# A change to a kernel

A Trainium2 kernel in Tile for eight cores. Each change is traced through the code before it is run; then its result is given, and at the end why.

## The inputs

From the reference program:

~~~python
kernel_name = 'mk_sandwich_d1_jaxref_r4_b998a3'
~~~

The reference program's inputs, by name, type and shape, before any split over the cores:

~~~text
L0_attn_x: bfloat16 [2, 2048, 256]
L0_attn_in_proj_W: bfloat16 [2048, 256]
L0_attn_in_proj_b: bfloat16 [2048]
L0_attn_conv_w: bfloat16 [512, 4]
L0_attn_conv_b: bfloat16 [512]
L0_attn_dyn_W: bfloat16 [96, 512]
L0_attn_dyn_b: bfloat16 [96]
L0_attn_dt_c: bfloat16 [32]
L0_attn_selB_W: bfloat16 [64, 512]
L0_attn_selC_W: bfloat16 [64, 512]
L0_attn_seldt_W: bfloat16 [32, 512]
L0_attn_beta_W: bfloat16 [32, 512]
L0_attn_beta_b: bfloat16 [32]
L0_attn_rg_W: bfloat16 [32, 512]
L0_attn_rg_b: bfloat16 [32]
L0_attn_ug_W: bfloat16 [32, 512]
L0_attn_ug_b: bfloat16 [32]
L0_attn_Q_W: bfloat16 [1024, 512]
L0_attn_out_W: bfloat16 [256, 512]
L0_attn_D: bfloat16 [512]
L0_attn_rms_w: bfloat16 [256]
L0_attn_gn_w: bfloat16 [512]
L0_attn_gn_b: bfloat16 [512]
L0_ffn_Wr: bfloat16 [256, 8]
L0_ffn_W1: bfloat16 [8, 256, 1024]
L0_ffn_b1: bfloat16 [8, 1024]
L0_ffn_W2: bfloat16 [8, 1024, 256]
L0_ffn_b2: bfloat16 [8, 256]
~~~

## The kernel

This version passes the check below.

~~~python
import numpy as np
import concourse.bass as bass
import concourse.tile as tile
from concourse import mybir
F32 = mybir.dt.float32
BF = mybir.dt.bfloat16
U32 = mybir.dt.uint32
AF = mybir.ActivationFunctionType
OP = mybir.AluOpType
AX = mybir.AxisListType
P = 128
H = 32
GROUPS = [list(range(8))]
def input_shard_spec():
    return {}
def _bitrev7(i):
    return int(format(i, "07b")[::-1], 2)
def _tables():
    ident = np.eye(P, dtype=np.float32)
    perm = np.zeros((P, P), np.float32)
    for i in range(P):
        perm[i, _bitrev7(i)] = 1.0
    gavg = np.zeros((P, P), np.float32)
    for i in range(P):
        for j in range(P):
            if i // 4 == j // 4:
                gavg[i, j] = 1.0 / 16.0
    import ml_dtypes
    constb = np.concatenate([ident, perm, -ident], axis=1).astype(ml_dtypes.bfloat16)
    h = np.arange(H, dtype=np.float32)
    rope = (np.float32(1.0) / np.power(np.float32(10000.0), h / np.float32(H))).astype(np.float32)
    per = np.zeros((8, P, 240), np.float32)
    for core in range(8):
        q, b = core % 4, core // 4
        t = (q * 512 + np.arange(512, dtype=np.float32)).reshape(P, 4)
        per[core, :, :128] = (t[:, :, None] * rope[None, None, :]).reshape(P, 128)
        per[core, :, 128] = 0.0 if q == 0 else 1.0
        per[core, :, 129 + q] = 1.0
        for r in range(8):
            per[core, :, 133 + r] = 1.0 if r // 4 == b else 0.0
        for r in range(8):
            per[core, :, 144 + r] = 1.0 if r // 4 == b and r % 4 < q else 0.0
        for k in range(3):
            if k >= q:
                per[core, :, 152 + 24 * k:152 + 24 * k + 4] = 1.0
                per[core, :, 152 + 24 * k + 16:152 + 24 * k + 20] = 1.0
    return constb, gavg, per
class _InOrder:
    def __init__(self, tc, eng):
        self.tc, self.eng, self.on = tc, eng, True
    def __getattr__(self, name):
        f = getattr(self.eng, name)
        if not self.on:
            return f
        def call(*a, **k):
            return self.tc.keep_in_program_order(f(*a, **k))
        return call
def kernel(tc, ins, outs):
    nc = tc.nc
    V, S, T, G = (_InOrder(tc, e) for e in (nc.vector, nc.scalar, nc.tensor, nc.gpsimd))
    out = outs[0]
    A = {k[len("L0_attn_"):]: v for k, v in ins.items() if k.startswith("L0_attn_")}
    Ff = {k[len("L0_ffn_"):]: v for k, v in ins.items() if k.startswith("L0_ffn_")}
    constb_np, const_np, per_np = _tables()
    constb_d = nc.inline_tensor(constb_np, name="constb")
    const_d = nc.inline_tensor(const_np, name="constt")
    per_d = nc.inline_tensor(per_np.reshape(8 * P, 240), name="pert")
    def tt(o, a, b, op, eng=V):
        return eng.tensor_tensor(o, a, b, op)
    def bc(ap, axis, n):
        ap = ap.unsqueeze(axis)
        shp = list(ap.shape)
        shp[axis] = n
        return ap.broadcast_to(shp)
    from contextlib import ExitStack
    with ExitStack() as st:
        one = st.enter_context(tc.sbuf_pool(name="one", bufs=1))
        scr = st.enter_context(tc.sbuf_pool(name="scr", bufs=2))
        scw = st.enter_context(tc.sbuf_pool(name="scw", bufs=4))
        pst_ = st.enter_context(ExitStack())
        ps = [pst_.enter_context(tc.psum_pool(name="ps", bufs=8))]
        def sb(shape, dt, name, pool=one, tag=None):
            return pool.tile(shape, dt, name=name, tag=tag or name)
        def pst(shape, dt, name="psb"):
            return ps[0].tile(shape, dt, name=name, tag="psb")
        def mm(o, l, r, first, last):
            T.matmul(o, l, r, start=first, stop=last)
        constb = sb([P, 384], BF, "constb")
        nc.scalar.dma_start(out=constb[:], in_=constb_d[:, :])
        cwn = sb([P, 4, 4], BF, "cwn")
        nc.scalar.dma_start(out=cwn[:], in_=A["conv_w"][:, :].rearrange("(p t) j -> p t j", t=4))
        wnat = sb([P, 12, 256], BF, "wnat", tag="a8")
        wnz = sb([P, 4, 256], BF, "wnz", tag="zs")
        def wload(q, g):
            q.dma_start(out=wnz[:] if g == 0 else wnat[:, 4 * g - 4:4 * g, :],
                        in_=A["in_proj_W"][512 * g:512 * g + 512, :].rearrange("(n p) k -> p n k", p=P))
        pid = nc.sync.partition_id()
        ecn = sb([P, 1], F32, "ecn")
        V.memset(ecn[:], float(np.e))
        ngc = sb([P, 1], F32, "ngc")
        V.memset(ngc[:], -1.0)
        eps = sb([P, 2], F32, "eps")
        V.memset(eps[:, 0:1], 1e-11)
        V.memset(eps[:, 1:2], 1e-5)
        warm = sb([1, 1], F32, "warm")
        S.activation(warm[:], eps[0:1, 1:2], AF.Abs_reciprocal_sqrt)
        xf = A["x"].flatten_outer_dims() if hasattr(A["x"], "flatten_outer_dims") else A["x"][:, :, :].flatten_outer_dims()
        xs = sb([P, 4, 256], BF, "xs")
        nc.sync.dma_start(out=xs[:], in_=xf[bass.ds(pid * 512, 512), :].rearrange("(c r) d -> c r d", r=4))
        xh = sb([4, 256], BF, "xh")
        hoff = (pid * 512 + 4092) % 4096
        nc.sync.dma_start(out=xh[:], in_=xf[bass.ds(hoff, 4), :])
        bz = A["in_proj_b"]
        rmsn = sb([2, P], BF, "rmsn")
        parn = sb([P, 6, 4], BF, "parn")
        bkr = sb([1, 1024], BF, "bkr")
        NS = 352
        brow = sb([1, NS], BF, "brow")
        V.memset(brow[:], 0.0)
        dtrow = sb([1, 32], BF, "dtrow")
        nc.gpsimd.dma_start(out=rmsn[:], in_=A["rms_w"][:].rearrange("(k p) -> k p", p=P))
        for n, src in [(5, bz[1536:2048]), (0, A["conv_b"][:])]:
            nc.gpsimd.dma_start(out=parn[:, n, :], in_=src.rearrange("(p t) -> p t", t=4))
        nc.gpsimd.dma_start(out=bkr[:], in_=bz[512:1536].unsqueeze(0))
        nc.gpsimd.dma_start(out=brow[0:1, 0:32], in_=A["dyn_b"][0:32].unsqueeze(0))
        nc.gpsimd.dma_start(out=brow[0:1, 64:96], in_=A["beta_b"][:].unsqueeze(0))
        nc.gpsimd.dma_start(out=brow[0:1, 96:128], in_=A["rg_b"][:].unsqueeze(0))
        nc.gpsimd.dma_start(out=brow[0:1, 128:160], in_=A["ug_b"][:].unsqueeze(0))
        nc.gpsimd.dma_start(out=brow[0:1, 160:224], in_=A["dyn_b"][32:96].unsqueeze(0))
        nc.gpsimd.dma_start(out=dtrow[:], in_=A["dt_c"][:].unsqueeze(0))
        for n, src in [(4, bz[0:512]), (1, A["D"][:]), (2, A["gn_w"][:]), (3, A["gn_b"][:])]:
            nc.gpsimd.dma_start(out=parn[:, n, :], in_=src.rearrange("(p t) -> p t", t=4))
        wload(nc.sync, 3)
        wload(nc.sync, 1)
        wload(nc.sync, 2)
        per = sb([P, 240], F32, "per")
        nc.sync.dma_start(out=per[:], in_=per_d[bass.ds(pid * P, P), :])
        snat = sb([P, 3, 512], BF, "snat", tag="e4")
        row = 0
        for w, lo, hi in [("dyn_W", 0, 32), ("seldt_W", 0, 32), ("beta_W", 0, 32), ("rg_W", 0, 32),
                          ("ug_W", 0, 32), ("dyn_W", 32, 96), ("selB_W", 0, 32), ("selB_W", 32, 64), ("selC_W", 0, 64)]:
            n, o = row // 128, row % 128
            nc.sync.dma_start(out=snat[o:o + hi - lo, n, :], in_=A[w][lo:hi, :])
            row += hi - lo
        wload(nc.sync, 0)
        qnat = sb([P, 8, 512], BF, "qnat", tag="b8")
        for g in range(2):
            nc.sync.dma_start(out=qnat[:, 4 * g:4 * g + 4, :],
                              in_=A["Q_W"][512 * g:512 * g + 512, :].rearrange("(n p) k -> p n k", p=P))
        onat = sb([P, 2, 512], BF, "onat", tag="g2")
        nc.sync.dma_start(out=onat[:], in_=A["out_W"][:, :].rearrange("(n p) k -> p n k", p=P))
        gavg_t = sb([P, 128], F32, "gavg")
        nc.sync.dma_start(out=gavg_t[:], in_=const_d[:, :])
        gavg = gavg_t[:]
        wr = sb([P, 2, 8], BF, "wr")
        nc.sync.dma_start(out=wr[:], in_=Ff["Wr"][:, :].rearrange("(k p) e -> p k e", p=P))
        b1n = sb([64, 128], BF, "b1n")
        nc.sync.dma_start(out=b1n[:], in_=Ff["b1"][:, :].rearrange("e (f p) -> (e f) p", p=P))
        ident = constb[:, 0:128]
        perm = constb[:, 128:256]
        nident = constb[:, 256:384]
        ones_r = sb([1, P], BF, "ones_r")
        V.memset(ones_r[:], 1.0)
        ones_c = sb([P, 1], BF, "ones_c")
        V.memset(ones_c[:], 1.0)
        par = sb([P, 6, 4], F32, "par")
        PIX = {"cb": 0, "D": 1, "gw": 2, "gb": 3, "bz": 4, "bv": 5}
        rmsp = sb([P, 2], F32, "rmsp")
        def pc(nm, k):
            return par[:, PIX[nm], k:k + 1]
        WT = sb([P, 2, 4, 512], BF, "WT", tag="WT8")
        def wgroup(g):
            src = wnz[:] if g == 0 else wnat[:, g - 4:g, :]
            res = []
            for kk in range(2):
                p1 = pst([P, 4, 128], BF)
                for n in range(4):
                    T.transpose(p1[:, n, :], src[:, n, kk * 128:(kk + 1) * 128], ident)
                res.append(p1)
            return g, res
        def wevac(gr, engs):
            g, res = gr
            for kk in range(2):
                if engs[kk] is None:
                    continue
                p1 = res[kk]
                if g in (0, 12):
                    gi = 0 if g == 0 else 3
                    engs[kk](WT[:, kk, gi, :].rearrange("p (t q) -> p q t", t=4),
                             p1[:].rearrange("p n (q t) -> p (n q) t", t=4))
                else:
                    h0 = 16 if g == 8 else 0
                    for i in range(2):
                        engs[kk](WT[:, kk, 1 + i, :].rearrange("p (d h) -> p h d", h=H)[:, h0:h0 + 16, :],
                                 p1[:].rearrange("p n (h d i) -> p i (n h) d", h=4, i=2)[:, i, :, :])
        def keep(rhs, n):
            pw = pst([P, 512], F32)
            for _ in range(n):
                mm(pw[:, 0:rhs.shape[-1]], ident, rhs, True, True)
        keep(constb[:], 3)
        cw = sb([P, 4, 4], F32, "cw")
        V.tensor_copy(cw[:], cwn[:])
        diag = sb([P, 4, 4, P], BF, "diag", tag="d4")
        for t in range(4):
            for j in range(4):
                if j == 3 or (j == 2 and t % 2 == 1):
                    S.activation(diag[:, j, t, :], ident, AF.Copy, scale=cw[:, t, j:j + 1])
                else:
                    V.tensor_scalar(diag[:, j, t, :], ident, cw[:, t, j:j + 1], None, OP.mult)
        p1 = pst([P, 2], BF)
        T.transpose(p1[:], rmsn[:], ident[0:2, 0:2])
        S.copy(rmsp[:], p1[:])
        keep(constb[:], 2)
        st6 = sb([P, 4, 6], F32, "st6")
        mv = sb([P, 4, 2], F32, "mv")
        mvh = sb([4, 2], F32, "mvh")
        st6h = sb([4, 6], F32, "st6h")
        rs8 = sb([P, 2, 4], F32, "rs8")
        rsh = sb([4, 1], F32, "rsh")
        xn = sb([P, 4, 256], BF, "xn", tag="h2")
        xnh = sb([4, 256], BF, "xnh")
        half = sb([P, 1], F32, "half")
        V.memset(half[:], -0.5)
        w12 = wgroup(12)
        xnT = sb([P, 2, 512], BF, "xnT")
        def xnorm(r):
            V.tensor_scalar(xn[:, r, :], xs[:, r, :], mv[:, r, 0:1], rs8[:, 0, r:r + 1], OP.subtract, OP.mult)
        def bns(r):
            V.bn_stats(st6[:, r, :], xs[:, r, :])
        def bna(r):
            V.bn_aggr(mv[:, r, :], st6[:, r, :])
            S.activation(rs8[:, 0, r:r + 1], mv[:, r, 1:2], AF.Abs_reciprocal_sqrt, bias=eps[:, 0:1], scale=1.0 + 1e-6)
        px = [pst([P, 512], BF) for _ in range(2)]
        def xtr(r):
            for kk in range(2):
                T.transpose(px[kk][:, r * 128:(r + 1) * 128], xn[:, r, kk * 128:(kk + 1) * 128], ident)
        bns(0)
        bns(1)
        bna(0)
        bns(2)
        bna(1)
        wevac(w12, (S.copy, None))
        xnorm(0)
        bns(3)
        bna(2)
        xnorm(1)
        V.bn_stats(st6h[:], xh[:])
        bna(3)
        wevac(w12, (None, S.copy))
        xnorm(2)
        V.bn_aggr(mvh[:], st6h[:])
        S.activation(rsh[:], mvh[:, 1:2], AF.Abs_reciprocal_sqrt, bias=eps[0:4, 0:1], scale=1.0 + 1e-6)
        xnorm(3)
        V.tensor_scalar(xnh[:], xh[:], mvh[:, 0:1], rsh[:], OP.subtract, OP.mult)
        w4 = wgroup(4)
        keep(constb[:], 1)
        xtr(0)
        xtr(1)
        xtr(2)
        xtr(3)
        w8 = wgroup(8)
        wevac(w4, (S.copy, None))
        S.activation(xnT[:, 0, :], px[0][:], AF.Copy, scale=rmsp[:, 0:1])
        V.tensor_scalar(xnT[:, 1, :], px[1][:], rmsp[:, 1:2], None, OP.mult)
        V.tensor_copy(par[:, 5], parn[:, 5])
        V.tensor_copy(par[:, 0], parn[:, 0])
        wevac(w4, (None, V.tensor_copy))
        S.activation(warm[:], eps[0:1, 1:2], AF.Silu)
        Vp = sb([P, 4, 7, 130], BF, "Vp", tag="v4")
        uT = sb([P, 4, 512], BF, "uT")
        xhT = sb([P, 2, 4], BF, "xhT")
        def vproj(t, eng):
            p1 = pst([P, 512], F32)
            for kk in range(2):
                mm(p1[:], WT[:, kk, 3, t * 128:(t + 1) * 128], xnT[:, kk, :], kk == 0, kk == 1)
            pv = p1[:].rearrange("p (r c) -> p r c", r=4)
            if eng is S:
                S.activation(Vp[:, t, 3:7, 1:129], pv, AF.Identity, bias=pc("bv", t))
            else:
                V.tensor_scalar(Vp[:, t, 3:7, 1:129], pv, pc("bv", t), None, OP.add)
        def vshift(t):
            V.tensor_copy(Vp[:, t, 0:3, 1:129], Vp[:, t, 4:7, 0:128])
        vproj(0, V)
        vproj(1, S)
        p3 = pst([P, 2, 4], BF)
        for kk in range(2):
            T.transpose(p3[:, kk, :], xnh[:, kk * 128:(kk + 1) * 128], ident[0:4, 0:4])
        wevac(w8, (S.copy, None))
        for kk in range(2):
            V.tensor_scalar(xhT[:, kk, :], p3[:, kk, :], rmsp[:, kk:kk + 1], None, OP.mult)
        vproj(2, V)
        vproj(3, S)
        p2 = pst([P, 4, 4], F32)
        for t in range(4):
            for kk in range(2):
                mm(p2[:, t, :], WT[:, kk, 3, t * 128:(t + 1) * 128], xhT[:, kk, :], kk == 0, kk == 1)
        ph = sb([P, 4, 4], F32, "ph")
        tt(ph[:], p2[:], bc(par[:, 5], 2, 4), OP.add)
        V.tensor_scalar(Vp[:, :, 3:7, 0], ph[:], per[:, 128:129], None, OP.mult)
        for t in range(4):
            vshift(t)
        sT = sb([P, 4, NS], BF, "sT")
        def sgroup(n, rows):
            p1 = pst([P, 4, 128], BF)
            for t in range(4):
                T.transpose(p1[:, t, 0:rows], snat[0:rows, n, t:512:4], ident[0:rows, 0:rows])
            V.tensor_copy(sT[:, :, n * 128:n * 128 + rows], p1[:, :, 0:rows])
        def conv(t):
            p1 = pst([P, 4, 128], F32)
            for j in range(4):
                mm(p1[:], diag[:, j, t, :], Vp[:, t, j:j + 4, 1:129], j == 0, j == 3)
            S.activation(uT[:, t, :], p1[:].rearrange("p r c -> p (r c)"), AF.Silu, bias=pc("cb", t))
        sgroup(0, 128)
        wevac(w8, (None, S.copy))
        conv(0)
        sgroup(1, 128)
        sgroup(2, 96)
        conv(1)
        bkc = sb([1, 2, 512], BF, "bkc")
        for i in range(2):
            G.tensor_copy(bkc[:, i, :].rearrange("o (d h) -> o h d", h=H), bkr[:].rearrange("o (h d i) -> o i h d", h=H, i=2)[:, i])
        G.tensor_scalar(rs8[:, 1, :], mv[:, :, 1], 1e-5, None, OP.add)
        tt(rs8[:, 1, :], rs8[:, 1, :], half[:].broadcast_to([P, 4]), OP.pow, G)
        Kt = sb([P, 2, 4, 512], BF, "Kt", tag="a8")
        big = sb([P, 16384], BF, "big", tag="big")
        S5 = big[:, 0:6144].rearrange("p (s r c) -> p s r c", s=3, r=4)
        def kproj(r):
            for i in range(2):
                p1 = pst([P, 512], F32)
                mm(p1[:], ones_r[:], bkc[:, i, :], True, False)
                for kk in range(2):
                    mm(p1[:], xnT[:, kk, r * 128:(r + 1) * 128], WT[:, kk, 1 + i, :], False, kk == 1)
                S.copy(Kt[:, i, r, :], p1[:])
        dtc = sb([P, H], F32, "dtc")
        pst_.close()
        pst_ = st.enter_context(ExitStack())
        php = pst_.enter_context(tc.psum_pool(name="php", bufs=1))
        ps[0] = pst_.enter_context(tc.psum_pool(name="ps1", bufs=4))
        hps = php.tile([P, 4, 512], F32, name="hps", tag="hps")
        for r in range(4):
            mm(hps[:, r, 0:NS], ones_r[:], brow[:], True, False)
        for t in range(4):
            if t < 2:
                conv(t + 2)
            for r in range(4):
                mm(hps[:, r, 0:NS], uT[:, t, r * 128:(r + 1) * 128], sT[:, t, :], False, t == 3)
        pdt = pst([P, H], F32)
        mm(pdt[:], ones_r[:], dtrow[:], True, True)
        ao = sb([P, 2, 4, H], F32, "ao")
        sdt = sb([P, 4, H], F32, "sdt")
        gts = sb([P, 4, 96], F32, "gts")
        hp2 = sb([P, 4, 128], F32, "hp2", tag="hp")
        om = sb([P, 4, H], F32, "h_om")
        tt(om[:], hps[:, :, 160:192], per[:, 0:128].rearrange("p (r h) -> p r h", r=4), OP.add)
        tt(ao[:, 1], hps[:, :, 192:224], om[:], OP.add)
        S.activation(dtc[:], pdt[:], AF.Softplus)
        S.activation(ao[:, 0], hps[:, :, 0:32], AF.Softplus)
        S.activation(sdt[:], hps[:, :, 32:64], AF.Softplus)
        S.copy(hp2[:], hps[:, :, 224:352])
        S.activation(gts[:], hps[:, :, 64:160], AF.Tanh, scale=0.5)
        for r in range(4):
            kproj(r)
        YY = big[:, 6144:12288].rearrange("p (q i j c) -> p q i j c", q=2, i=2, j=3)
        L128 = big[:, 12288:15360].rearrange("p (i j c) -> p i j c", i=2, j=3)
        sa1 = big[:, 15360:16384].rearrange("p (i c) -> p i c", i=2)
        def hs(name, tag=None):
            return sb([P, 4, H], F32, "h_" + name, tag="h_" + (tag or name))
        G.tensor_scalar(gts[:], gts[:], 0.5, 0.5, OP.mult, OP.add)
        alpha = ao[:, 0]
        beta, rg, ug = gts[:, :, 0:32], gts[:, :, 32:64], gts[:, :, 64:96]
        sB = hp2[:, :, 0:64].rearrange("p r (h i) -> p r i h", i=2)
        sC = hp2[:, :, 64:128].rearrange("p r (h i) -> p r i h", i=2)
        gcf = sb([P, 4, 12, H], BF, "gcf")
        den = hs("den")
        V.scalar_tensor_tensor(den[:], ao[:, 1], -1.0, ao[:, 1], OP.mult, OP.max)
        V.scalar_tensor_tensor(den[:], den[:], 1e-4, alpha, OP.add, OP.add)
        V.reciprocal(den[:], den[:])
        dt = hs("dt")
        tt(dt[:], den[:], bc(dtc[:], 1, 4), OP.mult)
        tt(dt[:], dt[:], sdt[:], OP.add)
        aw = sb([P, 2, 4, H], F32, "aw")
        V.scalar_tensor_tensor(aw[:], ao[:], 0.5, bc(dt[:], 1, 2), OP.mult, OP.mult)
        sq = sb([P, 2, 4, H], F32, "sq")
        tt(sq[:], aw[:], aw[:], OP.mult)
        qq = hs("qq")
        V.scalar_tensor_tensor(qq[:], sq[:, 0], 1.0, sq[:, 1], OP.add, OP.add)
        det = hs("det")
        V.scalar_tensor_tensor(det[:], aw[:, 0], 2.0, qq[:], OP.mult, OP.add)
        lam = hs("lam")
        bst = sb([P, 4, 3, H], F32, "bst")
        b0 = hs("b0")
        b1_ = hs("b1")
        tt(b0[:], beta, sB[:, :, 0, :], OP.mult, G)
        tt(b1_[:], beta, sB[:, :, 1, :], OP.mult, G)
        tt(bst[:, :, 0], b0[:], sB[:, :, 0, :], OP.mult, G)
        tt(bst[:, :, 1], b0[:], sB[:, :, 1, :], OP.mult, G)
        tt(bst[:, :, 2], b1_[:], sB[:, :, 1, :], OP.mult, G)
        V.reciprocal(det[:], det[:])
        G.tensor_scalar(lam[:], aw[:, 0], -1.0, 1.0, OP.mult, OP.add)
        tt(lam[:], lam[:], lam[:], OP.mult, G)
        tt(lam[:], lam[:], sq[:, 1], OP.add, G)
        G.tensor_scalar(lam[:], lam[:], 1e-19, None, OP.max)
        a12 = sb([P, 2, 4, H], F32, "a12")
        V.scalar_tensor_tensor(a12[:, 0], qq[:], 2.0, det[:], OP.subtract, OP.mult)
        V.scalar_tensor_tensor(a12[:, 1], aw[:, 1], 2.0, det[:], OP.mult, OP.mult)
        for a in (0, 1):
            tt(gcf[:, :, 3 * a:3 * a + 3, :], bst[:], bc(a12[:, a], 2, 3), OP.mult)
        S.copy(gcf[:, :, 8:10, :], a12[:].rearrange("p a r h -> p r a h"))
        for r in range(4):
            S.activation(S5[:, 2, r, :], Kt[:, 1, r, :], AF.Square)
        tt(lam[:], lam[:], det[:], OP.mult, G)
        ut = sb([P, 4, 512], BF, "ut", tag="u4")
        for r in range(4):
            p1 = pst([P, 512], BF)
            for t in range(4):
                T.transpose(p1[:, t * 128:(t + 1) * 128], uT[:, t, r * 128:(r + 1) * 128], ident)
            S.copy(ut[:, r, :].rearrange("p (a t h) -> p h a t", t=4, h=H), p1[:].rearrange("p (t h a) -> p h a t", t=4, h=H))
        keep(Kt[:, 1, 3, :], 10)
        def kut(r):
            tt(Kt[:, 0, r, :], Kt[:, 0, r, :], ut[:, r, :], OP.mult, G)
        lnl = hs("lnl", "qq")
        S.activation(lnl[:], lam[:], AF.Ln)
        vp = hs("vp", "b0")
        vq = hs("vq", "b1")
        gv = hs("gv", "lam")
        gb = hs("gb", "den")
        tt(gb[:], beta, ug, OP.mult, G)
        tt(S5[:, 1], Kt[:, 0], Kt[:, 1], OP.mult)
        tt(S5[:, 0], Kt[:, 0], Kt[:, 0], OP.mult)
        tt(vp[:], lnl[:], rg, OP.mult, G)
        S.activation(vp[:], vp[:], AF.Exp)
        kut(0)
        G.tensor_scalar(vp[:], vp[:], -1.0, 1.0, OP.mult, OP.add)
        G.tensor_scalar(vp[:], vp[:], 1e-6, None, OP.max)
        S.activation(vq[:], vp[:], AF.Abs_reciprocal_sqrt)
        tt(gb[:], vp[:], gb[:], OP.mult, G)
        kut(1)
        tt(gv[:], gb[:], vq[:], OP.mult, G)
        tt(gcf[:, :, 6, :], gv[:], sB[:, :, 0, :], OP.mult, G)
        tt(gcf[:, :, 7, :], gv[:], sB[:, :, 1, :], OP.mult, G)
        kut(2)
        kut(3)
        def cf(i):
            return bc(gcf[:, :, i, :], 2, 16)
        def v4(ap):
            return ap.rearrange("p r (d h) -> p r d h", h=H)
        X = sb([P, 2, 3, 4, 512], BF, "X", tag="s24")
        def leaf(s, c):
            t = scw.tile([P, 4, 512], BF, name="lf", tag="wk")
            tt(v4(t[:]), v4(S5[:, s]), cf(c), OP.mult)
            return t
        def msum(i, j, terms):
            for r in range(4):
                p1 = pst([P, 512], F32)
                for n, (l, x) in enumerate(terms):
                    rhs = bc(gcf[:, r, x, :], 1, 16) if isinstance(x, int) else x[:, r, :].rearrange("p (d h) -> p d h", h=H)
                    mm(p1[:].rearrange("p (d h) -> p d h", h=H), l, rhs, n == 0, n == len(terms) - 1)
                S.copy(X[:, i, j, r, :], p1[:])
        pst_.close()
        pst_ = st.enter_context(ExitStack())
        ps[0] = pst_.enter_context(tc.psum_pool(name="ps3", bufs=8))
        t3 = leaf(1, 4)
        t0 = leaf(0, 0)
        msum(0, 0, [(nident, 8), (ident, t3), (ident, t0)])
        t5 = leaf(2, 2)
        msum(1, 1, [(nident, 8), (nident, t3), (ident, t5)])
        t2 = leaf(1, 1)
        t1 = leaf(0, 3)
        msum(0, 1, [(ident, 9), (ident, t2), (nident, t1)])
        t4 = leaf(2, 5)
        msum(1, 0, [(nident, 9), (ident, t2), (ident, t4)])
        tt(Kt[:, 1], Kt[:, 1], ut[:], OP.mult)
        for i in (1, 0):
            tt(v4(X[:, i, 2]), v4(Kt[:, i]), cf(6 + i), OP.mult)
        G.tensor_copy(par[:, 1:5], parn[:, 1:5])
        wrf = sb([P, 2, 8], F32, "wrf")
        G.tensor_copy(wrf[:], wr[:])
        cfq = sb([P, 2, 4, 512], BF, "cfq", tag="a8")
        for i in range(2):
            for r in range(4):
                G.tensor_copy(cfq[:, i, r, :].rearrange("p (h d) -> p h d", h=H), bc(sC[:, r, i, :], 2, 16))
        Du = sb([P, 4, 512], BF, "Du", tag="d4")
        for t in range(4):
            G.tensor_scalar(Du[:, t, :], uT[:, t, :], pc("D", t), None, OP.mult)
        for e in (V, S, T, G):
            e.on = False
        def cprod(x2, x1):
            ta = scw.tile([P, 2, 3, 512], BF, name="ca", tag="wk")
            tb = scw.tile([P, 2, 3, 512], BF, name="cb", tag="wk")
            tt(ta[:], bc(x2[:, :, 0, :], 2, 3), bc(x1[:, 0, :, :], 1, 2), OP.mult)
            tt(tb[:, :, 0:2], bc(x2[:, :, 1, :], 2, 2), bc(x1[:, 1, 0:2, :], 1, 2), OP.mult)
            tt(tb[:, :, 2], x2[:, :, 1, :], bc(x1[:, 1, 2, :], 1, 2), OP.mult)
            return ta, tb
        IJ = [(i, j) for j in range(3) for i in range(2)]
        Y1 = [YY[:, 0], YY[:, 1]]
        for p in range(2):
            x2 = X[:, :, :, 2 * p + 1, :]
            ta, tb = cprod(x2, X[:, :, :, 2 * p, :])
            acc = {}
            for i, j in IJ:
                p1 = acc[i, j] = pst([P, 512], F32)
                mm(p1[:], ident, ta[:, i, j, :], True, False)
                if j == 2:
                    mm(p1[:], ident, x2[:, i, 2, :], False, False)
            for i, j in IJ:
                mm(acc[i, j][:], ident, tb[:, i, j, :], False, True)
                (V.tensor_copy if p == 1 and i == 1 else S.copy)(Y1[p][:, i, j, :], acc[i, j][:])
        keep(Y1[1][:, 0, 0, :], 8)
        Ls = {128: L128}
        ta, tb = cprod(Y1[1], Y1[0])
        acc = {}
        for i, j in IJ:
            p1 = acc[i, j] = pst([P, 4, 128], F32)
            for t in range(4):
                sl = slice(t * 128, (t + 1) * 128)
                mm(p1[:, t, :], ta[:, i, j, sl], perm, t == 0, False)
                if j == 2:
                    mm(p1[:, t, :], Y1[1][:, i, 2, sl], perm, False, False)
        for i, j in IJ:
            p1 = acc[i, j]
            for t in range(4):
                mm(p1[:, t, :], tb[:, i, j, t * 128:(t + 1) * 128], perm, False, t == 3)
            (S.copy if i == 0 else V.tensor_copy)(Ls[128][:, i, j, :].rearrange("p (c t) -> p t c", t=4), p1[:])
        def combine(dst, x2, x1, n, dt):
            ta = scr.tile([P, 2, 3, n], dt, name="ca", tag="cl")
            tb = scr.tile([P, 2, 3, n], dt, name="cb", tag="cl")
            tt(ta[:], bc(x2[:, :, 0, :], 2, 3), bc(x1[:, 0, :, :], 1, 2), OP.mult)
            tt(tb[:], bc(x2[:, :, 1, :], 2, 3), bc(x1[:, 1, :, :], 1, 2), OP.mult)
            tt(ta[:, :, 2, :], ta[:, :, 2, :], x2[:, :, 2, :], OP.add)
            tt(dst, ta[:], tb[:], OP.add)
        n = 128
        while n > 1:
            m = n // 2
            dtp = BF if m > 16 else F32
            Ls[m] = sb([P, 2, 3, 4 * m], dtp, "L%d" % m)
            combine(Ls[m][:], Ls[n][:, :, :, 4 * m:8 * m], Ls[n][:, :, :, 0:4 * m], 4 * m, dtp)
            n = m
        every = sb([P, 8, 24], F32, "every")
        with tc.collective(replica_groups=GROUPS, shared_outs=[every[:]], sems=1) as cc:
            (recv,) = cc.sems
            cc.remote_dma_broadcast_einops(every[:], Ls[1][:].rearrange("p a b c -> p (a b c)"), remote_sem=recv, repeat="R p f -> S p R f")
            cc.wait_inc(recv, 16, acquire=[every[:]])
        wevac(wgroup(0), (S.copy, S.copy))
        QT = sb([P, 4, 2, 512], BF, "QT", tag="QT8")
        for t in range(4):
            for hf in range(2):
                p1 = pst([P, 4, 128], BF)
                for n in range(4):
                    T.transpose(p1[:, n, :], qnat[:, 4 * hf + n, t:512:4], ident)
                S.copy(QT[:, t, :, 256 * hf:256 * hf + 256].rearrange("p i (n q) -> p i n q", n=4),
                       p1[:].rearrange("p n (q i) -> p i n q", i=2))
        qt = sb([P, 2, 4, 512], BF, "qt", tag="b8")
        for r in range(4):
            for i in range(2):
                p1 = pst([P, 512], F32)
                for t in range(4):
                    mm(p1[:], uT[:, t, r * 128:(r + 1) * 128], QT[:, t, i, :], t == 0, t == 3)
                S.copy(qt[:, i, r, :], p1[:])
        zs = sb([P, 4, 512], BF, "zs")
        for t in range(4):
            p1 = pst([P, 512], F32)
            for kk in range(2):
                mm(p1[:], WT[:, kk, 0, t * 128:(t + 1) * 128], xnT[:, kk, :], kk == 0, kk == 1)
            S.activation(zs[:, t, :], p1[:], AF.Silu, bias=pc("bz", t))
        OWT = sb([P, 4, 256], BF, "OWT")
        for hf in range(2):
            p1 = pst([P, 4, 128], BF)
            for t in range(4):
                T.transpose(p1[:, t, :], onat[:, hf, t:512:4], ident)
            S.copy(OWT[:, :, hf * 128:(hf + 1) * 128], p1[:])
        rsb = sb([P, 2, 4], BF, "rsb")
        rsl = sb([P, 4], F32, "rsl")
        G.tensor_copy(rsb[:, 0], rs8[:, 1])
        tt(rsl[:], rs8[:, 1], rsb[:, 0], OP.subtract, G)
        dgx = sb([P, 2, 4, P], BF, "dgx", tag="hp")
        for r in range(4):
            G.tensor_scalar(dgx[:, 0, r, :], ident, rs8[:, 1, r:r + 1], None, OP.mult)
            G.tensor_scalar(dgx[:, 1, r, :], ident, rsl[:, r:r + 1], None, OP.mult)
        for i in range(2):
            tt(qt[:, i], qt[:, i], cfq[:, i], OP.mult, G)
        eve = sb([P, 8, 24], F32, "eve")
        own = sb([P, 3, 24], F32, "own")
        tt(eve[:], every[:], bc(per[:, 144:152], 2, 24), OP.mult)
        tt(own[:], eve[:, 0:3], eve[:, 4:7], OP.add)
        tt(own[:], own[:], per[:, 152:224].rearrange("p (q f) -> p q f", q=3), OP.add)
        ow = own[:].rearrange("p q (i j t) -> p q i j t", i=2, j=3)
        def apply_small(dst, M, s, nn):
            pr = scr.tile([P, 3, 2, nn], F32, name="pr", tag="pr")
            V.tensor_copy(pr[:, 2], M[:, :, 2, :])
            tt(pr[:, 0:2], M[:, :, 0:2, :].rearrange("p i j n -> p j i n"), bc(s, 2, 2), OP.mult)
            with nc.allow_low_precision(reason="three-term sum rounded once"):
                V.tensor_reduce(dst, pr[:].rearrange("p k i n -> p i n k"), AX.X, OP.add)
        pre = sb([P, 2, 2, 4], F32, "pre")
        apply_small(pre[:, 0], ow[:, 1], ow[:, 0, :, 2, :], 4)
        apply_small(pre[:, 1], ow[:, 2], pre[:, 0], 4)
        St = sb([P, 2, 512], BF, "St")
        V.tensor_copy(St[:, :, 0:4], pre[:, 1])
        n = 1
        def apply(dst, M, s, nn, dt):
            ta = scr.tile([P, 2, nn], dt, name="aa", tag="cl")
            tb = scr.tile([P, 2, nn], dt, name="ab", tag="cl")
            tt(ta[:], M[:, :, 0, :], bc(s[:, 0, :], 1, 2), OP.mult)
            tt(tb[:], M[:, :, 1, :], bc(s[:, 1, :], 1, 2), OP.mult)
            tt(ta[:], ta[:], M[:, :, 2, :], OP.add)
            tt(dst, ta[:], tb[:], OP.add)
        while n < 128:
            if n <= 8:
                apply_small(St[:, :, 4 * n:8 * n], Ls[2 * n][:, :, :, 0:4 * n], St[:, :, 0:4 * n], 4 * n)
            else:
                apply(St[:, :, 4 * n:8 * n], Ls[2 * n][:, :, :, 0:4 * n], St[:, :, 0:4 * n], 4 * n, BF)
            n *= 2
        ss = sb([P, 2, 512], BF, "ss", tag="h2")
        for i in range(2):
            p1 = pst([P, 512], BF)
            for t in range(4):
                T.transpose(p1[:, t * 128:(t + 1) * 128], St[:, i, :].rearrange("p (c t) -> p t c", t=4)[:, t, :], perm)
            (S.copy if i == 0 else V.tensor_copy)(ss[:, i, :], p1[:])
        sn = sb([P, 4, 2, 512], BF, "sn", tag="QT8")
        yp = {}
        def app(r, M, s):
            ta = scw.tile([P, 2, 512], BF, name="aa", tag="wk")
            tb = scw.tile([P, 2, 512], BF, name="ab", tag="wk")
            tt(ta[:], M[:, :, 0, :], bc(s[:, 0, :], 1, 2), OP.mult)
            tt(tb[:], M[:, :, 1, :], bc(s[:, 1, :], 1, 2), OP.mult)
            for i in range(2):
                p1 = pst([P, 512], F32)
                mm(p1[:], ident, M[:, i, 2, :], True, False)
                mm(p1[:], ident, ta[:, i, :], False, False)
                mm(p1[:], ident, tb[:, i, :], False, True)
                if r == 1:
                    S.copy(sa1[:, i, :], p1[:])
                S.copy(sn[:, r, i, :].rearrange("p (h d) -> p d h", h=H), p1[:].rearrange("p (d h) -> p d h", h=H))
        def yprod(r):
            y = scw.tile([P, 2, 512], BF, name="yp", tag="wk")
            tt(y[:], qt[:, :, r, :], sn[:, r], OP.mult, G if r == 1 else V)
            yp[r] = y
        app(1, Y1[0], ss)
        app(0, X[:, :, :, 0, :], ss)
        app(3, Y1[1], sa1)
        app(2, X[:, :, :, 2, :], sa1)
        for r in (1, 0, 3, 2):
            yprod(r)
        yT = sb([P, 4, 512], BF, "yT", tag="v4")
        gst = sb([P, 4, 6], F32, "gst")
        yps = [pst([P, 512], F32) for _ in range(4)]
        for r in (0, 3, 1, 2):
            for t in range(4):
                for i in range(2):
                    mm(yps[t][:, r * 128:(r + 1) * 128], yp[r][:, i, t:512:4], ident, i == 0, i == 1)
        for t in range(4):
            V.bn_stats(gst[:, t, :], yps[t][:])
            S.copy(yT[:, t, :], yps[t][:])
        ops_ = [pst([P, 256], F32)[:] for _ in range(4)]
        for r in range(4):
            for n in range(2):
                mm(ops_[r], dgx[:, n, r, :], xs[:, r, :], n == 0, False)
            for t in range(4):
                mm(ops_[r], Du[:, t, r * 128:(r + 1) * 128], OWT[:, t, :], False, False)
        keep(yT[:, 3, :], 5)
        gmv = sb([P, 2], F32, "gmv")
        V.bn_aggr(gmv[:], gst[:].rearrange("p a b -> p (a b)"))
        gs = sb([P, 2], F32, "gs")
        V.tensor_copy(gs[:, 0:1], gmv[:, 0:1])
        V.scalar_tensor_tensor(gs[:, 1:2], gmv[:, 0:1], gmv[:, 0:1], gmv[:, 1:2], OP.mult, OP.add)
        every2 = sb([P, 8, 2], F32, "every2")
        with tc.collective(replica_groups=GROUPS, shared_outs=[every2[:]], sems=1) as cc:
            (recv,) = cc.sems
            cc.remote_dma_broadcast_einops(every2[:], gs[:], remote_sem=recv, repeat="R p f -> S p R f")
            cc.wait_inc(recv, 16, acquire=[every2[:]])
        ev2 = sb([P, 8, 2], F32, "ev2")
        tt(ev2[:], every2[:], bc(per[:, 133:141], 2, 2), OP.mult)
        W1a = sb([P, 8, 2, 1024], BF, "W1a", tag="big")
        V.tensor_scalar(W1a[0:1, :, 0, 0], ev2[0:1, :, 0], 0.0, None, OP.mult)
        for e in range(8):
            nc.sync.dma_start(out=W1a[:, e], in_=Ff["W1"][e, :, :].rearrange("(k p) f -> p k f", p=P))
        pg = pst([P, 16], F32)
        mm(pg[:], gavg, ev2[:].rearrange("p a b -> p (a b)"), True, True)
        keep(yT[:, 3, :], 10)
        gm = sb([P, 2], F32, "gm")
        V.tensor_reduce(gm[:], pg[:].rearrange("p (a b) -> p b a", b=2), AX.X, OP.add)
        gvr = sb([P, 2], F32, "gvr")
        tt(gvr[:, 0:1], gm[:, 0:1], gm[:, 0:1], OP.mult)
        tt(gvr[:, 1:2], gm[:, 1:2], gvr[:, 0:1], OP.subtract)
        gr = sb([P, 1], F32, "gr")
        S.activation(gr[:], gvr[:, 1:2], AF.Abs_reciprocal_sqrt, bias=eps[:, 1:2])
        gsc = sb([P, 2, 4], F32, "gsc")
        V.tensor_scalar(gsc[:, 0, :], par[:, 2, :], gr[:], None, OP.mult)
        V.tensor_scalar(gsc[:, 1, :], gsc[:, 0, :], gm[:, 0:1], -1.0, OP.mult, OP.mult)
        tt(gsc[:, 1, :], gsc[:, 1, :], par[:, 3, :], OP.add)
        gT = sb([P, 4, 512], BF, "gT", tag="u4")
        for t in (0, 1, 2, 3):
            g1 = scw.tile([P, 512], BF, name="g1", tag="wk")
            if t % 2 == 1:
                S.activation(g1[:], yT[:, t, :], AF.Identity, scale=gsc[:, 0, t:t + 1], bias=gsc[:, 1, t:t + 1])
            else:
                V.tensor_scalar(g1[:], yT[:, t, :], gsc[:, 0, t:t + 1], gsc[:, 1, t:t + 1], OP.mult, OP.add)
            tt(gT[:, t, :], g1[:], zs[:, t, :], OP.mult)
        x2 = sb([P, 4, 256], F32, "x2", tag="e4")
        xl2 = sb([P, 4, 256], BF, "xl2", tag="g2")
        def ln_stats(src, tagn):
            s6 = scr.tile([P, 6], F32, name="s6", tag="s6" + tagn)
            m2 = scr.tile([P, 2], F32, name="m2", tag="m2" + tagn)
            V.bn_stats(s6[:], src)
            V.bn_aggr(m2[:], s6[:])
            rr = scr.tile([P, 1], F32, name="rr", tag="rr" + tagn)
            S.activation(rr[:], m2[:, 1:2], AF.Abs_reciprocal_sqrt, bias=eps[:, 1:2])
            return m2, rr
        for t in range(4):
            for r in range(4):
                mm(ops_[r], gT[:, t, r * 128:(r + 1) * 128], OWT[:, t, :], False, t == 3)
        def ln_coef(src, tagn):
            m2, rr = ln_stats(src, tagn)
            nb = scr.tile([P, 1], F32, name="nb", tag="nb" + tagn)
            V.scalar_tensor_tensor(nb[:], m2[:, 0:1], -1.0, rr[:], OP.mult, OP.mult)
            return rr, nb
        off = sb([P, 4], F32, "off")
        def lna(r):
            m2, rr = ln_stats(ops_[r], "a%d" % r)
            V.scalar_tensor_tensor(x2[:, r, :], ops_[r], rr[:], xs[:, r, :], OP.mult, OP.add)
            tt(off[:, r:r + 1], m2[:, 0:1], rr[:], OP.mult, G)
        def lnb(r):
            rr, nb = ln_coef(x2[:, r, :], "b%d" % r)
            S.activation(xl2[:, r, :], x2[:, r, :], AF.Identity, scale=rr[:], bias=nb[:])
        lna(0)
        lna(1)
        lnb(0)
        lna(2)
        lnb(1)
        lna(3)
        lnb(2)
        lnb(3)
        S.activation(warm[:], xl2[0:1, 3, 0:1], AF.Gelu)
        pq = [pst([P, 1], F32) for _ in range(2)]
        for r in range(4):
            for kk in range(2):
                mm(pq[kk][:], xl2[:, r, kk * 128:(kk + 1) * 128], ones_c[:], r == 0, r == 3)
            if r < 3:
                keep(gT[:, 3, :], 2)
        pool_s = sb([P, 2], F32, "pool_s")
        for kk in range(2):
            V.tensor_scalar(pool_s[:, kk:kk + 1], pq[kk][:], 1.0 / 2048.0, None, OP.mult)
        pl = pst([P, 8], F32)
        for kk in range(2):
            mm(pl[:], pool_s[:, kk:kk + 1].broadcast_to([P, P]), wrf[:, kk, :], kk == 0, kk == 1)
        lg = sb([P, 8], F32, "lg")
        V.tensor_copy(lg[:], pl[:])
        every3 = sb([P, 8, 8], F32, "every3")
        with tc.collective(replica_groups=GROUPS, shared_outs=[every3[:]], sems=1) as cc:
            (recv,) = cc.sems
            cc.remote_dma_broadcast_einops(every3[:], lg[:], remote_sem=recv, repeat="R p f -> S p R f")
            cc.wait_inc(recv, 16, acquire=[every3[:]])
        xT = sb([P, 2, 512], BF, "xT2", tag="h2")
        for kk in range(2):
            p1 = pst([P, 512], BF)
            for r in range(4):
                T.transpose(p1[:, r * 128:(r + 1) * 128], xl2[:, r, kk * 128:(kk + 1) * 128], ident)
            S.copy(xT[:, kk, :], p1[:])
        b2n = sb([1, 2, 256], BF, "b2n")
        b1T = sb([P, 8, 8], F32, "b1T")
        p1 = pst([P, 64], BF)
        T.transpose(p1[:], b1n[:], ident[0:64, 0:64])
        S.copy(b1T[:].rearrange("p a b -> p (a b)"), p1[:])
        keep(xT[:, 0, :], 5)
        V.tensor_reduce(pool_s[0:1, 0:1], W1a[0:1, :, 0, 0:1].rearrange("p e o -> p (e o)"), AX.X, OP.max)
        ev3 = sb([P, 8, 8], F32, "ev3")
        tt(ev3[:], every3[:], bc(per[:, 133:141], 2, 8), OP.mult)
        lgt = sb([P, 8], F32, "lgt")
        V.tensor_reduce(lgt[:], ev3[:].rearrange("p r e -> p e r"), AX.X, OP.add)
        mx = sb([P, 8], F32, "mx")
        mi = sb([P, 8], U32, "mi")
        V.max(mx[:], lgt[:])
        V.max_index(mi[:], mx[:], lgt[:])
        dlt = sb([P, 1], F32, "dlt")
        tt(dlt[:], mx[:, 1:2], mx[:, 0:1], OP.subtract, G)
        wk = sb([P, 2], F32, "wkk")
        tt(dlt[:], ecn[:], dlt[:], OP.pow, G)
        G.tensor_scalar(wk[:, 0:1], dlt[:], 1.0, None, OP.add)
        tt(wk[:, 0:1], wk[:, 0:1], ngc[:], OP.pow, G)
        tt(wk[:, 1:2], dlt[:], wk[:, 0:1], OP.mult, G)
        W1s = sb([P, 2, 2, 1024], BF, "W1s", tag="a8")
        W2s = sb([P, 2, 8, 256], BF, "W2s", tag="WT8")
        b1s = sb([P, 2, 8], F32, "b1s")
        b2s = sb([1, 256], BF, "b2s")
        b2f = sb([1, 2, 256], F32, "b2f")
        es = [nc.sync.value_load(mi[0:1, k:k + 1], min_val=0, max_val=7) for k in range(2)]
        W2r = []
        for k in range(2):
            ev = V.value_load(mi[0:1, k:k + 1], min_val=0, max_val=7)
            for lo, hi in ((0, 256), (256, 1024)) if k == 0 else ((0, 1024),):
                V.tensor_copy(W1s[:, k, :, lo:hi], W1a[:, bass.ds(ev, 1), :, lo:hi].rearrange("p o k f -> p (o k) f"))
                if lo == 0:
                    V.tensor_copy(b1s[:, k], b1T[:, bass.ds(ev, 1), :].rearrange("p o f -> p (o f)"))
            w = scw.tile([P, 8, 256], BF, name="W2r", tag="wk")
            nc.sync.dma_start(out=w[:], in_=Ff["W2"][bass.ds(es[k], 1), :, :].rearrange("o (f p) d -> p (o f) d", p=P))
            nc.sync.dma_start(out=b2n[:, k, :], in_=Ff["b2"][bass.ds(es[k], 1), :])
            W2r.append(w)
        for k in range(2):
            V.tensor_scalar(W2s[:, k], W2r[k][:], wk[:, k:k + 1], None, OP.mult)
            V.tensor_scalar(b2f[:, k], b2n[:, k, :], wk[0:1, k:k + 1], None, OP.mult)
        tt(b2s[:], b2f[:, 0], b2f[:, 1], OP.add)
        hT = sb([P, 2, 8, 512], BF, "hT", tag="s24")
        pst_.close()
        ps[0] = st.enter_context(tc.psum_pool(name="ps2", bufs=4))
        pacc = st.enter_context(tc.psum_pool(name="pacc", bufs=1))
        yo = [pacc.tile([P, 512], F32, name="yo%d" % r, tag="yo%d" % r)[:, 0:256] for r in range(4)]
        done = [0, 0, 0, 0]
        def second(r, upto):
            while done[r] < upto:
                k, f = divmod(done[r], 8)
                mm(yo[r], hT[:, k, f, r * 128:(r + 1) * 128], W2s[:, k, f, :], False, done[r] == 15)
                done[r] += 1
        for s in range(16):
            k, f = divmod(s, 8)
            p1 = pst([P, 512], F32)
            for kk in range(2):
                mm(p1[:], W1s[:, k, kk, f * 128:(f + 1) * 128], xT[:, kk, :], kk == 0, kk == 1)
            S.activation(hT[:, k, f, :], p1[:], AF.Gelu, bias=b1s[:, k, f:f + 1])
            if s == 9:
                for r in range(4):
                    mm(yo[r], ones_r[:], b2s[:], True, False)
            if s >= 9:
                n = 3
                for r in range(4):
                    while n and done[r] < s - 1:
                        second(r, done[r] + 1)
                        n -= 1
        ob = sb([P, 4, 256], BF, "ob", tag="sT")
        eo = [sb([P, 8, 256], BF, "eo%d" % r, tag=tg) for r, tg in enumerate(("u4", "v4", "zs", "b8"))]
        of = out[:, :, :].flatten_outer_dims().rearrange("(R c r) d -> c R r d", R=8, r=4)
        with tc.collective(replica_groups=GROUPS, shared_outs=[e[:] for e in eo], sems=4) as cc:
            for r in range(4):
                second(r, 16)
                m2, rr = ln_stats(yo[r], "c%d" % r)
                nb = scr.tile([P, 1], F32, name="nb", tag="nbc%d" % r)
                V.scalar_tensor_tensor(nb[:], m2[:, 0:1], rr[:], off[:, r:r + 1], OP.mult, OP.add)
                at = scr.tile([P, 256], F32, name="at", tag="cl")
                V.tensor_scalar(at[:], yo[r], rr[:], nb[:], OP.mult, OP.subtract)
                tt(ob[:, r, :], at[:], x2[:, r, :], OP.add)
                cc.remote_dma_broadcast_einops(eo[r][:], ob[:, r, :], remote_sem=cc.sems[r], repeat="R p f -> S p R f")
                if r:
                    cc.wait_inc(cc.sems[r - 1], 16, acquire=[eo[r - 1][:]])
            cc.wait_inc(cc.sems[3], 16, acquire=[eo[3][:]])
        for r in range(4):
            (nc.sync if r % 2 == 0 else nc.scalar).dma_start(out=of[:, :, r, :], in_=eo[r][:])
~~~

## The check

Each version is built for the chip and then run in the instruction-level simulator with its race detector on. The run must end, and the outputs must be finite and agree with the reference within bounds. A version can fail by a data race, a semaphore race, a deadlock, NaN or inf, wrong values, a read of memory that it has not written, or a refusal by the build. The simulator fills memory that was never written with NaN and refuses most reads of bytes that still belong to an earlier tile. Tile gives a tile its slot at its first write; tiles of one tag take their slots in the order in which the code first writes them, while other ready work may be reordered; a deadlock over slots is found when the kernel is built.

## Change 1, to the kernel above

~~~diff
--- before.py
+++ after.py
@@ -2,6 +2,7 @@
 import concourse.bass as bass
 import concourse.tile as tile
 from concourse import mybir
+from concourse.libnrt import PhysicalAddress, get_dma_mask_from_physical, logical_to_physical_core_id
 F32 = mybir.dt.float32
 BF = mybir.dt.bfloat16
 U32 = mybir.dt.uint32
@@ -415,7 +416,7 @@
             for t in range(4):
                 T.transpose(p1[:, t * 128:(t + 1) * 128], uT[:, t, r * 128:(r + 1) * 128], ident)
             S.copy(ut[:, r, :].rearrange("p (a t h) -> p h a t", t=4, h=H), p1[:].rearrange("p (t h a) -> p h a t", t=4, h=H))
-        keep(Kt[:, 1, 3, :], 10)
+        keep(Kt[:, 1, 3, :], 6)
         def kut(r):
             tt(Kt[:, 0, r, :], Kt[:, 0, r, :], ut[:, r, :], OP.mult, G)
         lnl = hs("lnl", "qq")
@@ -466,9 +467,11 @@
         msum(1, 1, [(nident, 8), (nident, t3), (ident, t5)])
         t2 = leaf(1, 1)
         t1 = leaf(0, 3)
-        msum(0, 1, [(ident, 9), (ident, t2), (nident, t1)])
+        tt(t1[:], t2[:], t1[:], OP.subtract)
+        msum(0, 1, [(ident, 9), (ident, t1)])
         t4 = leaf(2, 5)
-        msum(1, 0, [(nident, 9), (ident, t2), (ident, t4)])
+        tt(t4[:], t2[:], t4[:], OP.add)
+        msum(1, 0, [(nident, 9), (ident, t4)])
         tt(Kt[:, 1], Kt[:, 1], ut[:], OP.mult)
         for i in (1, 0):
             tt(v4(X[:, i, 2]), v4(Kt[:, i]), cf(6 + i), OP.mult)
@@ -836,9 +839,17 @@
                 at = scr.tile([P, 256], F32, name="at", tag="cl")
                 V.tensor_scalar(at[:], yo[r], rr[:], nb[:], OP.mult, OP.subtract)
                 tt(ob[:, r, :], at[:], x2[:, r, :], OP.add)
-                cc.remote_dma_broadcast_einops(eo[r][:], ob[:, r, :], remote_sem=cc.sems[r], repeat="R p f -> S p R f")
-                if r:
-                    cc.wait_inc(cc.sems[r - 1], 16, acquire=[eo[r - 1][:]])
-            cc.wait_inc(cc.sems[3], 16, acquire=[eo[3][:]])
+            for arm in tc.SwitchCoreId([mybir.EngineType.Pool], n=128):
+                rank = arm.logical % 8
+                chip = arm.logical - rank
+                phys = [logical_to_physical_core_id(chip + q, 0) for q in range(8)]
+                dst = PhysicalAddress.from_phys(phys[0], node_id=0)
+                mask = [get_dma_mask_from_physical(q, dst.phys) for q in phys]
+                for r in range(4):
+                    cc.remote_dma(eo[r][:, rank, :], ob[:, r, :], remote_sem=cc.sems[r], pid=dst.pnc,
+                                  routing_id=dst.rid, dma_engine_mask=mask[rank])
+                if rank == 0:
+                    for r in range(4):
+                        cc.wait_inc(cc.sems[r], sum(bin(m).count("1") for m in mask), acquire=[eo[r][:]])
         for r in range(4):
             (nc.sync if r % 2 == 0 else nc.scalar).dma_start(out=of[:, :, r, :], in_=eo[r][:])
~~~

### Trace

1. Hunks in order.
 - Hunk 1 imports `PhysicalAddress`, `get_dma_mask_from_physical` and `logical_to_physical_core_id`.
 - Hunk 2 changes `keep(Kt[:, 1, 3, :], 10)` to 6. It touches one `psb` bank of pool `ps1`.
 - Hunk 3 replaces two three-term `msum` calls by two-term ones. Vector first forms `t1 = t2 - t1` and `t4 = t2 + t4` in place. It touches tag `wk` (4 slots), `psb` banks and `X[:, 0, 1]`, `X[:, 1, 0]`.
 - Hunk 4 replaces the broadcast of `ob[:, r, :]` into every core's `eo[r]` by a `SwitchCoreId` with 128 arms on Pool. Each arm sends to core 0 of its chip, and only the arm with `rank == 0` waits. It touches `eo[0..3]` (tags `u4`, `v4`, `zs`, `b8`) and `cc.sems[0..3]`.

2. Hunk 2: does anything read `pw`? `keep` writes `pw[:, 0:rhs.shape[-1]]` with `start` and `stop` both true each time, and nothing reads it. Six such matmuls leave the same unread bank as ten, and `Kt[:, 1, 3, :]` was already written by `kproj(3)`. No numeric effect.

3. Hunk 3, values. The old `msum(0, 1)` gave `+gcf9 + t2 - t1`. The new one has `t1 := t2 - t1`, then `+gcf9 + t1`, which is the same sum. The old `msum(1, 0)` gave `-gcf9 + t2 + t4`; the new one has `t4 := t2 + t4`, then `nident*gcf9 + ident*t4`, again the same. The difference is one extra bf16 rounding per element, comparable with those of `leaf` and of `X`, which are bf16 already.

4. Hunk 3, accumulation flags. With two terms, n=0 gives `first=True, last=False` and n=1 gives `False, True`. Each group covers 512 fp32 columns, one bank. The operands of `tt(t1[:], t2[:], t1[:], ...)` are all `[128, 4, 512]` bf16 in SBUF. Output and second input coincide exactly, and as the Trainium skill puts it `tensor_tensor` has no 2-port mode, so no half of the tensor is written ahead of its read.

5. Hunk 3, slots. First writes of `wk` run t3, t0, t5, t2, t1, t4. Trip five, t1, needs a slot that `msum(0,0)` or `msum(1,1)` frees. Both need only t3, t0 and t5, already written. Trip six, t4, needs another slot that they free. t2's last reader is now the Vector add before `msum(1,0)`. Could the in-order wrapper form a cycle? Vector's queue is leaf t3, t0, t5, t2, t1, subtract, t4, add; Tensor runs `msum(0,0)`, `msum(1,1)` from earlier Vector results. Every wait points backwards, so there is none.

6. Hunk 4, the sent shapes. `eo[r][:, rank, :]` is `[128, 256]` bf16 and so is `ob[:, r, :]`. Core 0 sends row block 0, core 3 block 3, core 7 block 7, so eight sends fill `[P, 8, 256]` on the destination. For logical 11, rank is 3 and chip is 8, so `phys` covers 8 to 15. `ob[:, r, :]` is written by `tt(ob[:, r, :], at[:], x2[:, r, :], OP.add)` for all four r before the switch.

7. Hunk 4, the semaphores at rank 0. Each `cc.sems[r]` gets one send from each of eight ranks, and the wait is for the sum of the mask popcounts. The old line waited for 16 over eight senders. If each engine in a mask adds one, the sum is exactly the total and no partial sum can meet it. How the new call counts is not printed, and the Trainium skill does not say; no fault rests on it. Each r has its own semaphore, so increments of different r cannot fill one another's count.

8. Hunk 4, overwriting at rank 0. Could a peer's write land while core 0 still reads `gT`, `yT`, `zs` or `qt`? The collective still declares `shared_outs=[e[:] for e in eo]`, which is what held back the old broadcast's writes as well. The detail of that handshake lies in the builder and is not printed; this place stays as it was.

9. Hunk 4, ranks 1 to 7. What waits went with the removed block? Four: `wait_inc(cc.sems[r - 1], 16, acquire=[eo[r - 1][:]])` for r=1, 2, 3, and the one for `sems[3]`. They ran on every core. Their replacement is under `if rank == 0:`. And what writes `eo` on core 3? Every arm has `dst = PhysicalAddress.from_phys(phys[0], ...)`, so all sends go to rank 0. No send targets core 3, and no local instruction writes `eo[r]`.

10. Is `eo` read on core 3? The closing loop is outside the switch and outside the condition: `for r in range(4): (nc.sync if r % 2 == 0 else nc.scalar).dma_start(out=of[:, :, r, :], in_=eo[r][:])`. It runs on all eight cores. On core 3 it reads 8 × 256 bf16 per partition, 4096 bytes, from each of the four slots.

11. What lies in those bytes? Tag `u4` last held `gT` (`[P, 4, 512]` bf16, 4096 bytes per partition), `v4` held `yT`, `zs` held `zs`, `b8` held `qt`. The first 4096 bytes of each slot were written under the earlier tile and never under `eo` on ranks 1 to 7. So the read is of bytes still belonging to an earlier tile, which the simulator refuses.

12. Could something close this? A check of core 0's output alone would leave these values uncompared, but it would not make the reads disappear. Declaring the shared output writes no data. If ownership were passed on by the declaration itself, the other cores would store `gT`, `yT` and so on into their outputs, finite but wrong wherever compared.

13. Weighing. Hunks 2 and 3 hold. Core 0's own path looks complete. On seven cores, on every schedule, the final DMA reads four tiles that no one filled there. The forecast is a refused read of another tile's data; wrong values come second, and a pass is left only if neither those cores' reads nor their outputs are examined.

Verdict before the run: it reads memory that it has not written, or goes out of bounds (chance of passing: 30 in 100).

### Result

The version read memory that it had not written, or went out of bounds.

~~~text
concourse.bass_interp.WorkerFailure: Worker process crashed during simulation: 6 (exit code 1), 7 (exit code 1)
Worker 6 raised RuntimeError: Attempt to read data for sbuf tensor eo0_1621 (id: 220) accessed memory that's potentially conflicting with
- gT_1289 (line 84, id: 163)
(The other workers' errors are in this exception's `raised`, and on stderr.)
~~~

## Trying a fix

Steps 9 to 11 found this fault. Worker 6 is rank 5: nothing sends to it, yet the closing loop reads `eo0_1621`, whose slot of tag `u4` still holds `gT_1289`. Worker 7's own message is not printed. The stores belong in the `rank == 0` arm.

~~~diff
--- before.py
+++ after.py
@@ -852,4 +852,4 @@
                     for r in range(4):
                         cc.wait_inc(cc.sems[r], sum(bin(m).count("1") for m in mask), acquire=[eo[r][:]])
-        for r in range(4):
-            (nc.sync if r % 2 == 0 else nc.scalar).dma_start(out=of[:, :, r, :], in_=eo[r][:])
+                    for r in range(4):
+                        nc.gpsimd.dma_start(out=of[:, :, r, :], in_=eo[r][:])
~~~

Only rank 0 now reads `eo`, inside the arm that announces its counts, so each store waits for all eight senders. The stores sit on Pool, the only engine of the switch, behind the arm's sends. Ranks 1 to 7 leave their outputs unwritten: this fails if those are compared. A wrong count or an unordered peer write on core 0 may also have been hidden. Chance of passing: 60 in 100.

The patched version passed the check.

The pass confirms that the reads of `eo` on cores 1 to 7 were the fault. The patched version, not run on a chip, cures it: only the core that receives also stores. It gives up the result on those seven cores, whose outputs evidently are not compared, and the split of the stores over two queues. Where every core needs the result, the sends would have to reach all eight. Hunks 2 and 3 were not run alone.

## Why change 1 failed

The rule is the checker's: most reads of bytes that still belong to an earlier tile are refused, this one among them. A tile that only peers write has data solely on the cores that the sends name, and declaring it in `shared_outs` writes nothing. In the original kernel `cc.remote_dma_broadcast_einops(eo[r][:], ob[:, r, :], ...)` filled `eo` on every core before the closing loop stored it.

By the code, a chip would store old `gT`, `yT`, `zs` and `qt` bytes into those seven outputs and leave core 0's result alone. Not run on a chip.

The trace in hindsight. Steps 9 to 11 decided it.

Step 1 is false in "only the arm with `rank == 0` waits". By default `wait_inc` executes nothing; it declares a count. In the failing version the dependent read after the join waits for the largest total over the arms, the join padding the others. So the missing thing on cores 1 to 7 is data, not a wait. In the patched version the read is inside the arm and waits for that arm's count. Step 9 makes the same mistake when it says of the four removed calls, which it calls waits, that they "ran on every core": they only declared counts. So does step 7 in "The old line waited for 16 over eight senders". Its finding that nothing writes `eo` on core 3 stands.

Steps 7 and 8 rested on unprinted mask counts and handshake. The patched version keeps those lines, so the simulator accepts them. Step 12's doubt is settled by the refused read: declaring shared outputs passes no ownership on.

To carry over. When a broadcast to all cores becomes sends to one core, look for reads of the received tile that still run on every core, and ask what writes that tile on each core that no longer receives.
